# A change to a kernel

A Trainium2 kernel in raw Bass. Each change is traced through the code before it is run; then its result is given, and at the end why.

## The inputs

From the reference program:

~~~python
kernel_name = 'mk_macaron_d1_jaxref_r4_bab598'
_drawn_inputs = setup_inputs
def setup_inputs(seed: int=0):
    np.random.seed(seed)
    _w = jnp.asarray
    def _L0_attn_setup():
        import jax, jax.numpy as jnp
        import numpy as np
        import math
        HIDDEN = 512
        NUM_HEADS = 16
        HEAD_SIZE = HIDDEN // NUM_HEADS
        BATCH = 2
        SEQ = 512
        key = jax.random.key(seed)
        k_x, k_wq, k_bq, k_wo, k_bo = jax.random.split(key, 5)
        scale_in = 1.0 / math.sqrt(HIDDEN)
        return {'x': jax.random.normal(k_x, (BATCH, SEQ, HIDDEN), dtype=jnp.float32), 'Wqkv': jax.random.normal(k_wq, (HIDDEN, 3 * HIDDEN), dtype=jnp.float32) * scale_in, 'bqkv': jax.random.normal(k_bq, (3 * HIDDEN,), dtype=jnp.float32) * 0.01, 'Wo': jax.random.normal(k_wo, (HIDDEN, HIDDEN), dtype=jnp.float32) * scale_in, 'bo': jax.random.normal(k_bo, (HIDDEN,), dtype=jnp.float32) * 0.01}
    _L0_attn_in = _L0_attn_setup()
    def _L0_ffn_setup():
        import jax, jax.numpy as jnp
        import numpy as np
        B, S, D_IN, D_OUT = (4, 512, 512, 512)
        EPS = 1e-10
        key = jax.random.key(seed)
        kx, kw, kb = jax.random.split(key, 3)
        x = jax.random.normal(kx, (B, S, D_IN), dtype=jnp.float32)
        weight = jax.random.normal(kw, (D_OUT, D_IN), dtype=jnp.float32) * 0.02
        bias = jax.random.normal(kb, (D_OUT,), dtype=jnp.float32) * 0.02
        return {'x': x, 'weight': weight, 'bias': bias}
    _L0_ffn_in = _L0_ffn_setup()
    _d = {'L0_attn_x': _L0_attn_in['x'], 'L0_attn_Wqkv': _L0_attn_in['Wqkv'], 'L0_attn_bqkv': _L0_attn_in['bqkv'], 'L0_attn_Wo': _L0_attn_in['Wo'], 'L0_attn_bo': _L0_attn_in['bo'], 'L0_ffn_weight': _L0_ffn_in['weight'], 'L0_ffn_bias': _L0_ffn_in['bias']}
    _x0 = _d['L0_attn_x']
    _d['L0_attn_x'] = jax.random.normal(jax.random.fold_in(jax.random.key(seed), 1), (4, 1024, 512), dtype=_x0.dtype)
    del _x0
    return _d
def setup_inputs(seed=0):
    import zlib
    import numpy as np
    out = dict(_drawn_inputs(seed))
    spreads = {}
    factors = {'L0_attn_bqkv': 5.845, 'L0_attn_bo': 5.996}
    for name, (base, spread) in spreads.items():
        noise = np.random.default_rng([zlib.crc32(name.encode()), seed]).standard_normal(out[name].shape)
        drawn = base * np.exp(spread * noise) if base else spread * noise
        out[name] = jnp.asarray(drawn.astype(out[name].dtype))
    for name, factor in factors.items():
        out[name] = (out[name] * factor).astype(out[name].dtype)
    return out
~~~

## The kernel

This version passes the check below. Parts that the changes do not touch are left out, as marked.

~~~python
from contextlib import ExitStack
import concourse.bass as bass
from concourse import mybir
F32 = mybir.dt.float32
F32R = mybir.dt.float32r
BF16 = mybir.dt.bfloat16
ALU = mybir.AluOpType
ACT = mybir.ActivationFunctionType
AX = mybir.AxisListType.X
P = 128
B, S, D = 4, 1024, 512
HEADS, HD = 16, 32
TILES = S // P
KC = D // P
GROUPS = HEADS // 4
CW = 512
CHUNKS = S // CW
QPC = CW // P
# ... lines 19 to 22 left out
HI, LO = 0, 1
K_, Q_ = 0, 1
W_COLUMN = {K_: D, Q_: 0}
# ... lines 26 to 32 stand in the diff
    c, kb = (0, i) if i < QPC else (1, i - QPC)
    return c, kb, max(0, P * kb - CW * c)
def diagonal(i):
    c, kb, _ = step_of(i)
    return kb >= QPC * c
def maxima(b, g, c):
# ... lines 39 to 162 stand in the diff
        for word in text.split():
            if word in nxt:
                u = next(nxt[word], None)
                if u is not None:
                    out.append(u)
                continue
            kind, *at = word.split(".")
# ... lines 170 to 176 stand in the diff
        return out
    def rows(text, b, ended):
        parts = (text.split("|") + ["", "", ""])[:4]
# ... lines 180 to 190 stand in the diff
USES = [u for s in SLOTS for u in s.uses()]
assert len(USES) == len(set(USES))
SPLIT = {u: n for n, u in enumerate([u for u in USES if u[0] in ("T1", "T2", "T3", "P", "M")])}
TRANSPOSED = [u for u in USES if u[0] in ("T1", "T2", "T3")]
# ... lines 195 to 210 stand in the diff
        holder, at, full, freed = [None] * RING, 0, 0, 0
        def take(u, n):
            nonlocal at
# ... lines 214 to 219 left out
        def use(u):
            nonlocal full, freed
            take(u, 4 if u[0] == "A" else 1)
            full += 1
            self.full[u] = full
            if u[0] != "V":
                self.freed[u] = freed
                freed += len(self.of[u])
# ... lines 228 to 237 left out
def macaron_kernel(nc, x, wqkv, bqkv, wo, bo, wf, bf, out):
    with ExitStack() as ctx:
        def sb(name, shape, dt=F32):
            return ctx.enter_context(nc.sbuf_tensor(name, shape, dt))
        def sem(name):
            return ctx.enter_context(nc.semaphore(name))
        xt = sb("xt", [P, NX, D])
        wfT = sb("wfT", [P, KC, D], F32R)
# ... lines 246 to 253 stand in the diff
        kT = [sb(f"kT{n}", [P, 2, S], F32R) for n in range(2)]
# ... lines 255 to 262 stand in the diff
        ident = sb("ident", [P, P])
        ones = sb("ones", [P, P])
        onesr = sb("onesr", [P, P], F32R)
        hb = sb("hb", [P, D])
        bo2 = sb("bo2", [P, D])
        bqk = sb("bqk", [P, 3 * KC])
# ... lines 269 to 278 left out
        bank = [ctx.enter_context(nc.psum_tensor(f"bank{n}", [P, CW], F32)) for n in range(8)]
        accv, accs = bank[6], bank[7]
        ring_full, ring_free, v_done = sem("ring_full"), sem("ring_free"), sem("v_done")
# ... lines 282 to 285 left out
        accv_free, acc_free = sem("accv_free"), sem("acc_free")
        rec_done, norm_done = sem("rec_done"), sem("norm_done")
        o_hi, o_split = sem("o_hi"), sem("o_split")
        w_hi, w_split = sem("w_hi"), sem("w_split")
        w_raw = [sem(f"w_raw{n}") for n in range(RAW)]
        w_kept = [sem(f"w_kept{n}") for n in range(len(WEIGHTS))]
# ... lines 292 to 305 left out
        def full(u):
            return BANKS.full[u]
        def freed(u, i=0):
            return BANKS.freed[u] + i + 1
        def psum(u, i=0):
            return bank[BANKS.of[u][i]][:, :]
# ... lines 312 to 317 left out
        def step(b, n):
            return b * NSTEP + n
        def blocks(u):
            return psum(u).rearrange("p (k n) -> p k n", k=KC)
        def bias_of(j, g):
            return bqk[:, KC * (j == K_) + g:KC * (j == K_) + g + 1]
        def xw(kind, b, t):
            return ("X1" if kind in ("T1", "F1", "T2", "X1") else "X3", b, t)
        def x_tile(w):
            return xt[:, XAT[w] % NX, :]
        def loaded(w):
# ... lines 329 to 338 stand in the diff
            return [(slice(0, D), v[:, :, :])]
        def v_of(b, g, kb, h):
            if b % 2 and g == VG:
                return vx[:, kb, HD * h:HD * h + HD]
            return v[:, kb, P * g + HD * h:P * g + HD * h + HD]
        def source(w):
            if w[0] == "QK":
                at = W_COLUMN[w[2]] + P * w[1]
                return wqkv[:, at:at + P].rearrange("(k p) n -> p k n", p=P)
            if w[0] == "WO":
# ... lines 349 to 364 stand in the diff
            def load_x(w):
                kind, b, t = w
                if XAT[w] >= NX:
                    sp.wait_ge(x_out[XAT[w] % NX], 16 * (XAT[w] // NX))
                if kind == "X3":
                    sp.wait_ge(*stored(("X1", b, t)))
                sp.dma_start(x_tile(w), (x if kind == "X1" else xscr)[b, P * t:P * t + P, :])\
                    .then_inc(x_in[XAT[w] % NX], 16)
            def load_raw(n):
                w = WEIGHTS[n]
                if n >= RAW:
                    sp.wait_ge(w_split, n - RAW + 1)
                to = raw(n).rearrange("p (k n) -> p k n", k=KC) if w[0] == "QK" else raw(n)
                sp.dma_start(to, source(w)).then_inc(w_raw[n % RAW], 16)
            sp.dma_start(prob[:, 0, :, :], wf.rearrange("(k p) n -> p k n", p=P)).then_inc(set_wf, 16)
            load_x(("X1", 0, 0))
            sp.dma_start(hb[:, :], bf.partition_broadcast(P)).then_inc(set_b, 16)
# ... lines 382 to 391 left out
            def keep(n):
                sp.wait_ge(w_split, n + 1)
                sp.dma_start(wscr[n], home(WEIGHTS[n]).bitcast(F32)).then_inc(w_kept[n], 16)
            def load_qk(u):
                _, b, g, j, _ = u
# ... lines 397 to 399 left out
                sp.wait_ge(w_kept[n], 16)
                sp.wait_ge(ring_full, full(u))
                sp.dma_start(wqk[:, j, :, :, :].rearrange("p l k n -> p l (k n)").bitcast(F32), wscr[n])\
                    .then_inc(wqk_in[j], 16)
            def rows(u):
                _, b, g, c = u
                sp.wait_ge(ring_free, freed(u))
                for part in (HI, LO):
                    sp.dma_start(mneg[part:P:HD, c, :].bitcast(F32), mrow[:, c, part, :].bitcast(F32))\
                        .then_inc(mrow_in[c], 16)
            def load(w):
                kind, b = w[0], w[1]
# ... lines 412 to 418 stand in the diff
                elif kind == "LV":
                    sp.wait_ge(ring_full, full(("O", b - 1, TILES - 1)))
                    for k in range(KC):
                        sp.wait_ge(w_kept[WAT["WV", k]], 16)
                        sp.dma_start(wvo[:, :, k, :].bitcast(F32), wscr[WAT["WV", k]]).then_inc(wv_in, 16)
            def store(u):
                kind, b, t = u
                w = xw(kind, b, t)
                if kind == "T2":
                    sp.wait_ge(xb_done[1], tile(b, t))
                    sp.dma_start(xscr[b, P * t:P * t + P, :], x_tile(w)).then_inc(x_out[XAT[w] % NX], 16)
                else:
# ... lines 431 to 443 stand in the diff
                    if u[0] == "M":
                        rows(u)
# ... lines 446 to 452 stand in the diff
        def _(pool):
            nc.gpsimd.memset(ident[:, :], 0.0).then_inc(set_pool, 1)
            nc.gpsimd.memset(mask[:, :], 0.0).then_inc(set_pool, 1)
            nc.gpsimd.memset(ones[:, :], 1.0).then_inc(set_pool, 1)
# ... lines 457 to 466 left out
            nc.gpsimd.tensor_scalar(hb[:, :], hb[:, :], 0.5, 0.0, ALU.mult, ALU.add).then_inc(set_hb, 1)
            pool.wait_ge(set_hb, 1)
            def weights(n):
                to = home(WEIGHTS[n])
                pool.wait_ge(w_hi, n + 1)
                nc.gpsimd.tensor_tensor(to[:, LO, :], raw(n), to[:, HI, :].bitcast(F32), ALU.subtract).then_inc(w_split, 1)
# ... lines 473 to 479 left out
            def add_bias(u):
                kind, b, t = u
                l = int(kind[1]) - 1
                to = x_tile(xw(kind, b, t))
                pool.wait_ge(hn_done[l], tile(b, t))
# ... lines 485 to 493 stand in the diff
                if s.step is not None:
                    i = s.step % STEPS
                    if diagonal(i):
                        n = step(b, s.step)
                        off = step_of(i)[2]
                        part = prob[:, n % 2, :, off:off + P]
                        pool.wait_ge(s_exp, 4 * n + 4)
# ... lines 501 to 509 stand in the diff
                        rsqrt(u[1], 2, u[2])
                for u in (SLOTS[k + 2].uses() if k + 2 < len(SLOTS) else []):
                    if u[0] == "T1":
                        rsqrt(u[1], 0, u[2])
# ... lines 514 to 521 stand in the diff
            setup = [("setup", k) for k in range(SETUP_USES)]
            dve.wait_ge(set_wf, 16)
            nc.vector.tensor_reduce(small[:, 0:1], wn.rearrange("p k n -> p (k n)"), AX, ALU.add,
                                    apply_absolute_value=True).then_inc(set_dve, 1)
            dve.wait_ge(ring_full, 1)
            nc.vector.tensor_scalar(small[:, 1:2], psum(setup[0])[:, 0:1], 1.0 / (D * D), None, ALU.mult).then_inc(ring_free, 1)
            dve.wait_ge(ring_free, 1)
            nc.vector.tensor_scalar(small[:, 2:3], small[:, 1:2], EPS_FFN, 0.5, ALU.add, ALU.mult).then_inc(set_dve, 1)
            nc.vector.tensor_scalar(small[:, 5:6], small[:, 1:2], 0.5, None, ALU.mult).then_inc(set_dve, 1)
            dve.wait_ge(set_dve, 3)
            nc.vector.tensor_scalar(small[:, 3:4], small[:, 2:3], -1.0, None, ALU.mult).then_inc(set_dve, 1)
# ... lines 533 to 536 left out
            nc.vector.scalar_tensor_tensor(flat[1], flat[0], small[:, 2:3], flat[1], ALU.is_gt, ALU.subtract)\
                .then_inc(set_dve, 1)
# ... lines 539 to 545 stand in the diff
                nc.vector.tensor_copy(wfT[:, k, :], psum(setup[1 + k])).then_inc(ring_free, 1)
            dve.wait_ge(ring_full, 6)
            nc.vector.tensor_tensor(bo2[:, :], psum(setup[5]), bo2[:, :], ALU.add).then_inc(ring_free, 1)
            def stats(w, l):
                _, b, t = w
                s = st6[:, l, t % 2, :]
                nc.vector.bn_stats(s, x_tile(w)).then_inc(st_done[l], 1)
                dve.wait_ge(st_done[l], tile(b, t))
                nc.vector.bn_aggr(mv[:, l, t, :], s).then_inc(mv_done[l], 1)
            def normal(u):
# ... lines 556 to 558 left out
                if k >= 2:
                    dve.wait_ge(ring_full, full(TRANSPOSED[k - 2]))
# ... lines 561 to 570 left out
            def residual(u, l):
                kind, b, t = u
                dve.wait_ge(ring_full, full(u))
                to = x_tile(xw(kind, b, t))
                if l == 1:
                    dve.wait_ge(*loaded(xw(kind, b, t)))
                    nc.vector.tensor_tensor(to, psum(u), to, ALU.add).then_inc(ring_free, 1)
                else:
                    dve.wait_ge(xb_done[l], tile(b, t))
                    nc.vector.scalar_tensor_tensor(to, psum(u), small[:, 5:6], to, ALU.mult, ALU.add).then_inc(ring_free, 1)
            def maximum(u):
                _, b, g, qb, kc = u
                c, r = qb // QPC, qb % QPC
                dve.wait_ge(ring_full, full(u))
                for h in range(4):
                    at = 4 * h + r
                    if kc < c:
                        nc.vector.tensor_reduce(mst[:, 1, at:at + 1], psum(u, h), AX, ALU.max).then_inc(ring_free, 1)
# ... lines 589 to 591 left out
                    if turn >= 2:
                        dve.wait_ge(ring_free, freed(*REDUCED_AT[turn - 2]))
                    nc.vector.tensor_tensor_reduce(junk[:, turn % 2, 0:n], psum(u, h)[:, 0:n], mask[:, CW - n:CW],
                                                   1.0, -3e38, ALU.add, ALU.max, mst[:, 2 * c, at:at + 1])\
                        .then_inc(ring_free, 1)
                if u == maxima(b, g, 1)[-1]:
# ... lines 598 to 616 stand in the diff
                    maximum(u)
                elif kind == "P":
                    _, b, g, j, c = u
                    to = (kT, qT)[j][g % 2][:, :, CW * c:CW * c + CW]
                    low(u, to[:, LO, :], psum(u), to[:, HI, :], (bias_of(j, g), ALU.add))
                elif kind == "M":
                    c = u[3]
                    low(u, mrow[:, c, LO, :], psum(u)[0:4 * QPC, 0:P], mrow[:, c, HI, :], (-1.0, ALU.mult))
                elif kind == "T2":
# ... lines 626 to 643 stand in the diff
                        for part in INVERT_BEFORE.get(i, []):
                            n = CHUNKS * g - 1
                            invert(*((b, n) if n >= 0 else (b - 1, NCH - 1)), part)
# ... lines 647 to 657 stand in the diff
                        dve.wait_ge(*loaded(w))
                        stats(w, 0)
# ... lines 660 to 663 left out
        def _(act):
            act.wait_ge(set_pool, 6)
            nc.scalar.activation(small[:, 6:7], ones[:, 0:1], ACT.Exp).then_inc(set_act, 1)
            nc.scalar.activation(small[:, 7:8], ones[:, 0:1], ACT.Identity).then_inc(set_act, 1)
            act.wait_ge(set_b, 48)
            def high(u):
                kind, b = u[0], u[1]
# ... lines 671 to 679 stand in the diff
                    i = nc.scalar.activation(mrow[:, u[3], HI, :], psum(u)[0:4 * QPC, 0:P], ACT.Identity, scale=-1.0)
# ... lines 681 to 687 stand in the diff
                act.wait_ge(ring_full, full(u))
                if b and t == 0:
                    act.wait_ge(value_done, step(b - 1, STEPS * VG))
                parts = v_parts(b)
                for at, to in parts:
                    i = nc.scalar.activation(to[:, t, :], psum(u)[:, at], ACT.Identity)
                i.then_inc(v_done, 1)
# ... lines 695 to 703 stand in the diff
                if at:
                    act.wait_ge(norm_done, at)
# ... lines 706 to 725 stand in the diff
                if u in SPLIT:
                    high(u)
                elif u[0] == "V":
                    keep_values(u)
            for k, s in enumerate(SLOTS):
                b = s.b
# ... lines 732 to 762 stand in the diff
        @block.tensor
        def _(pe):
            def bank_free(u, i=0):
# ... lines 766 to 768 left out
                if w[0] == "S":
                    pe.wait_ge(s_exp, 4 * step(w[1], w[2]) + n + 1)
                elif w[0] == "V":
                    pe.wait_ge(v_done, VALUES[w] + 1)
                else:
                    pe.wait_ge(ring_free, freed(w, n))
            setup = [("setup", k) for k in range(SETUP_USES)]
            pe.wait_ge(set_pool, 6)
            pe.wait_ge(set_dve, 1)
            nc.tensor.matmul(psum(setup[0])[:, 0:1], ones[:, :], small[:, 0:1], start=True, stop=True).then_inc(ring_full, 1)
            pe.wait_ge(set_dve, 6)
            for k in range(KC):
# ... lines 781 to 783 left out
                t.then_inc(ring_full, 1)
            pe.wait_ge(set_pool, 7)
# ... lines 786 to 792 stand in the diff
                terms = [(k, x, y) for k in range(KC) for x, y in ((HI, HI), (LO, HI), (HI, LO))]
                for n, (k, x, y) in enumerate(terms):
                    m = nc.tensor.matmul(psum(u), left(x, k), right(y, k), start=(n == 0), stop=(n == len(terms) - 1))
                m.then_inc(ring_full, 1)
            def use(u):
# ... lines 798 to 800 left out
                if kind in ("T1", "T2", "T3"):
                    t = u[2]
                    pe.wait_ge(hn_done[int(kind[1]) - 1], tile(b, t))
                    for k in range(KC):
                        m = nc.tensor.transpose(psum(u)[:, P * k:P * k + P], hn[:, TURN[u] % 2, P * k:P * k + P], ident[:, :])
                    m.then_inc(ring_full, 1)
# ... lines 807 to 813 stand in the diff
                                                 start=(k == 0 and part == HI), stop=(k == KC - 1 and part == LO))
                    m.then_inc(ring_full, 1)
                elif kind == "O":
# ... lines 817 to 823 stand in the diff
                    if b >= 2:
                        pe.wait_ge(wv_in, 16 * KC * (b - 1))
                    else:
                        pe.wait_ge(w_split, WAT["WV", KC - 1] + 1)
                    products(u, lambda x, k: hT[:, x, k, P * t:P * t + P], lambda y, k: wvo[:, y, k, :])
                elif kind == "P":
                    _, b, g, j, c = u
                    if g == 0:
                        pe.wait_ge(ring_free, freed(("T2", b, QPC * c + QPC - 1)))
                    if b or g:
                        pe.wait_ge(wqk_in[j], 16 * (group(b, g) - 1))
                    else:
                        pe.wait_ge(w_split, WAT["QK", g, j] + 1)
                    products(u, lambda x, k: wqk[:, j, x, k, :], lambda y, k: hT[:, y, k, CW * c:CW * c + CW])
                elif kind == "A":
                    _, b, g, qb, kc = u
# ... lines 840 to 842 left out
                    for term, (x, y) in enumerate(((HI, HI), (LO, HI), (HI, LO))):
                        for h in range(4):
                            if term == 0:
                                bank_free(u, h)
                            row = slice(HD * h, HD * h + HD)
# ... lines 848 to 850 left out
                elif kind == "M":
                    _, b, g, c = u
# ... lines 853 to 858 left out
            def scores(b, n):
                g, i = n // STEPS, n % STEPS
                c, kb, off = step_of(i)
                off = min(off, 2 * P)
                u = ("S", b, n)
                for term, (x, y) in enumerate(((HI, HI), (LO, HI), (HI, LO))):
                    for h in range(4):
                        if term == 0:
                            bank_free(u, h)
                        row = slice(HD * h, HD * h + HD)
# ... lines 869 to 872 left out
                for h in range(4):
                    row = slice(HD * h, HD * h + 2)
                    m = nc.tensor.matmul(psum(u, h)[:, off:CW], onesr[row, :], mneg[row, c, off:CW], start=False, stop=True)
                m.then_inc(s_full, 1)
            def values(b, n):
                g, i = n // STEPS, n % STEPS
                c, kb, off = step_of(i)
                at = step(b, n)
                if kb == 0 and at:
                    pe.wait_ge(accv_free, b * NCH + CHUNKS * g + c)
                if n == 0:
                    pe.wait_ge(v_done, TILES * (b + 1))
                if diagonal(i):
                    pe.wait_ge(masked, 2 * QPC * (b * GROUPS + g) + i % QPC + (QPC if c else 0) + 1)
                else:
                    pe.wait_ge(s_exp, 4 * at + 4)
                for h in range(4):
                    m = nc.tensor.matmul(accv[HD * h:HD * h + HD, off:CW], v_of(b, g, kb, h),
                                         prob[:, at % 2, h, off:CW], start=(kb == 0), stop=(kb == QPC * (c + 1) - 1))
                m.then_inc(value_done, 1)
            def sums(b, n):
                g, i = n // STEPS, n % STEPS
                c, kb, off = step_of(i)
                at = step(b, n)
                if kb == 0 and at:
                    pe.wait_ge(acc_free, b * NCH + CHUNKS * g + c)
                for h in range(4):
                    m = nc.tensor.matmul(accs[HD * h:HD * h + HD, off:CW], ones[:, 0:HD], prob[:, at % 2, h, off:CW],
                                         start=(kb == 0), stop=(kb == QPC * (c + 1) - 1))
# ... lines 902 to 924 stand in the diff
    import numpy as _np
    import concourse.bacc as _bacc
# ... lines 927 to 930 left out
    for name in _INS:
        a = _np.ascontiguousarray(inputs[name])
        arrays[f"in_{name}_dram"] = a
        args.append(nc.dram_tensor(f"in_{name}_dram", a.shape, _mybir.dt.from_np(a.dtype), kind="ExternalInput").ap())
    for i, (shape, dtype) in enumerate(_OUTS):
        dt = _mybir.dt.from_np(_np.dtype(dtype))
        args.append(nc.dram_tensor(f"out_{i}_dram", shape, dt, kind="ExternalOutput").ap())
# ... lines 938 to 941 left out
~~~

## The check

Each version is built for the chip and then run in the instruction-level simulator with its race detector on. The run must end, and the outputs must be finite and agree with the reference within bounds. A version can fail by a data race, a semaphore race, a deadlock, NaN or inf, wrong values, a read of memory that it has not written, or a refusal by the build. The simulator fills memory that was never written with NaN and refuses most reads of bytes that still belong to an earlier tile.

## Change 1, to the kernel above

~~~diff
--- before.py
+++ after.py
@@ -26,7 +26,7 @@
 STEPS = QPC + 2 * QPC
 NSTEP = STEPS * GROUPS
 NCH = CHUNKS * GROUPS
-NO = 2
+NO = 11
 NX = 7
 VG = GROUPS - 1
 def step_of(i):
@@ -39,124 +39,145 @@
     return [("A", b, g, QPC * c + r, kc) for r in range(QPC) for kc in range(c + 1)]
 def pieces(b, g):
     return [("P", b, g, K_, 0), ("P", b, g, Q_, 0), ("P", b, g, K_, 1), ("P", b, g, Q_, 1)]
-STEP_ROWS = (
-    "M P | | | X3.2",
-    " | | P O.0 | X3.3",
-    " | A | O.1",
-    "P | A | ",
-    " | A | O.2 T3.0 | X3.4",
-    "P | A | F2.0 T3.1",
-    "M | A | O.3 F2.1 T3.2 | X3.5",
-    " | A | F2.2 O.4 A",
-    " | A | O.5 T3.3 | X3.6",
-    " | A | F2.3 T3.4 O.6 | X3.7",
-    " | A | F2.4 T3.5 A",
-    " | A | O.7 F2.5",
-    "M P | | T3.6 | LV",
-    " | | P F2.6 T3.7",
-    " | A | F2.7",
-    "P | A | ",
-    " | A | ",
-    "P | A | ",
-    "M | A | ",
-    " | A | A",
-    " | A | ",
-    " | A | A | X1.0",
-    " | A | | X1.1",
-    " | A | | X1.2",
-    "M P | | | X1.3",
-    " | | P",
-    "P | A | T1.0 | X1.4",
-    "P | A | F1.0 T1.1 | X1.5",
-    " | A | F1.1 T1.2 | X1.6",
-    " | A | F1.2 T1.3 T2.0",
-    "M | A | F1.3 T1.4 T2.1",
-    " | A | F1.4 T1.5 T2.2 A | X1.7",
-    " | A | F1.5 T1.6 T2.3",
-    " | A | F1.6 T1.7 T2.4 A",
-    " | A | F1.7 T2.5",
-    " | A | T2.6",
+GROUP0_ROWS = (
+    "P | A | LO",
+    "P | A",
+    "M | A",
+    "P | A | X3.0",
+    "P | A | X3.1",
+    "O.0 | A | X3.2",
+    "O.1 | A",
+    "M T3.0 O.2 | A | X3.3",
+    "F2.0 | A",
+    "T3.1 O.3 | A | X3.4",
+    "F2.1 | A",
+    "O.4 | A",
+)
+GROUP1_ROWS = (
+    "P | A",
+    "T3.2 P | A",
+    "M F2.2 | A",
+    "P | A | X3.5",
+    "P | A",
+    "T3.3 O.5 | A | X3.6",
+    "F2.3 | A",
+    "M T3.4 O.6 | A | X3.7",
+    "F2.4 | A",
+    "T3.5 O.7 | A",
+    "T3.6 F2.5 | A | LV",
+    "T3.7 F2.6 | A",
+)
+GROUP2_ROWS = (
+    "P | A | X1.0",
+    "P | A | X1.1",
+    "M F2.7 | A | X1.2",
+    "T1.0 P | A | X1.3",
+    "T1.1 F1.0 P | A | X1.4",
+    "T1.2 F1.1 | A | X1.5",
+    "T2.0 T1.3 F1.2 | A | X1.6",
+    "M T2.1 T1.4 F1.3 | A | X1.7",
+    "T2.2 T1.5 F1.4 | A",
+    "T2.3 T1.6 F1.5 | A",
+    "T2.4 T1.7 F1.6 | A",
+    "T2.5 F1.7 | A",
 )
 GROUP3_ROWS = (
-    "M | | T2.7 V.0",
-    "P | | V.1",
-    "P | | V.2",
-    " | A | V.3",
-    " | A | V.4",
-    "P | A | V.5",
-    "P | A | V.6",
-    " | | V.7",
-    "M | A | A | LO",
-    " | A | A",
-    " | A | A | X3.0",
-    " | A | A | X3.1",
+    "T2.6 P | A",
+    "T2.7 P | A",
+    "M V.0 | A",
+    "P | A",
+    "P | A",
+    "V.1 | A",
+    "V.2 | A",
+    "M V.3 | A",
+    "V.4 | A",
+    "V.5 | A",
+    "V.6 | A",
+    "V.7 | A",
+)
+FIRST_ROWS = (
+    "P | A",
+    "P | A | | W",
+    "M | A",
+    "P | A | | W",
+    "P | A",
+    "V.4 | A | | W",
+    "V.5 | A",
+    "M V.6 | A | | W",
+    "V.7 | A",
+    " | A | | W",
+    " | A",
+    " | A | | W",
 )
 LAST_ROWS = (
-    "M | | | ",
+    " | A",
+    " | A",
+    "M",
     "",
     "",
-    "",
-    " | | | X3.0",
-    " | | | X3.1",
-    " | | | X3.2",
-    " | | O.0 | X3.3",
-    " | | O.1 | X3.4",
-    " | | O.2 T3.0 | X3.5",
-    " | | O.3 F2.0 T3.1 | X3.6",
-    " | | F2.1 T3.2",
+    " | | X3.0",
+    " | | X3.1",
+    "O.0 | | X3.2",
+    "O.1 | | X3.3",
+    "T3.0 O.2",
+    "F2.0 | | X3.4",
+    "T3.1 O.3 | | X3.5",
 )
 TAIL_ROWS = (
-    "F2.2 T3.3",
+    "T3.2 F2.1 | | X3.6",
+    "T3.3 F2.2 | | X3.7",
     "F2.3",
-    "O.4 | | | X3.7",
+    "O.4",
     "O.5",
-    "O.6 T3.4",
-    "O.7 F2.4 T3.5",
-    "F2.5 T3.6",
-    "F2.6 T3.7",
+    "T3.4 O.6",
+    "T3.5 F2.4",
+    "T3.6 F2.5 O.7",
+    "F2.6",
+    "T3.7",
     "F2.7",
 )
 HEAD_ROWS = (
-    "",
-    "",
-    "T1.0",
-    "F1.0 T1.1",
-    "F1.1 T1.2",
-    "F1.2 T1.3 T2.0",
-    "F1.3 T1.4 T2.1 | | | X1.7",
-    "F1.4 T1.5 T2.2",
-    "F1.5 T1.6 T2.3",
-    "F1.6 T1.7 T2.4",
-    "F1.7 P T2.5",
-    "P T2.6",
-    "T2.7 V.0",
-    "A V.1",
-    "A P",
-    "A P",
-    "A V.2",
-    "M A V.3",
-    "A V.4",
-    "A V.5",
-    "A V.6",
-    "A V.7",
-    "A",
-    "A",
-    "A",
+    " | | | W",
+    " | | | W",
+    "T1.0 | | | W",
+    "T1.1 F1.0 | | | W",
+    "T1.2 F1.1 | | | W",
+    "T2.0 T1.3 F1.2 | | | W",
+    "T2.1 T1.4 F1.3 | | X1.7",
+    "T2.2 T1.5 F1.4 | | | W",
+    "T2.3 T1.6 F1.5",
+    "T2.4 T1.7 F1.6 P | | | W",
+    "T2.5 F1.7 P",
+    "T2.6 | A",
+    "T2.7 V.0 | A",
+    "P | A",
+    "P | A",
+    "M V.1 | A | | W",
+    "V.2 | A A",
+    "V.3 | A A A | | W",
 )
-INVERT_BEFORE = {1: [0], 2: [1], 3: [2, 3]}
+INVERT_BEFORE = {1: [0], 2: [1], 3: [2], 4: [3]}
 INVERT_FIRST = {5: [0], 6: [1], 7: [2], 8: [3]}
 INVERT_LAST = {5: [0, 1], 6: [2, 3]}
+WEIGHTS = [("QK", 0, K_), ("QK", 0, Q_)] + [("WV", k) for k in range(KC)] + \
+    [("QK", g, j) for g in (1, 2, 3) for j in (K_, Q_)] + [("WO", g) for g in range(KC)]
+WAT = {w: n for n, w in enumerate(WEIGHTS)}
+DIRECT = 6
+RAW = 4
+KEPT = 3
 class Slot:
     def __init__(self, b, step, row, rows):
         self.b, self.step, self.row = b, step, row
-        self.first, self.second, self.third, self.loads = rows
+        self.whole, self.blocks, self.loads, weights = rows
+        self.weights = [n for _, n in weights]
     def uses(self):
-        return self.first + self.second + self.third
+        return self.whole + self.blocks
 def plan():
     nxt = {
         "P": iter([u for b in range(B) for g in range(GROUPS) for u in pieces(b, g)]),
         "A": iter([u for b in range(B) for g in range(GROUPS) for c in range(CHUNKS) for u in maxima(b, g, c)]),
         "M": iter([("M", b, g, c) for b in range(B) for g in range(GROUPS) for c in range(CHUNKS)]),
+        "W": iter([("W", n) for n in range(len(WEIGHTS))]),
     }
     def words(text, b, ended):
         out = []
@@ -170,7 +191,7 @@
             of = ended if kind in ("O", "T3", "F2", "X3") else b + 1
             if kind in ("LV", "LO"):
                 of = b
-                if not (1 if kind == "LV" else 0) <= b < B - 1:
+                if b < 1 or (kind == "LV" and b == B - 1):
                     continue
             if 0 <= of < B:
                 out.append((kind, of, *[int(a) for a in at]))
@@ -180,11 +201,12 @@
         return [words(part, b, ended) for part in parts]
     slots = [Slot(-1, None, q, rows(text, -1, -1)) for q, text in enumerate(HEAD_ROWS)]
     for b in range(B):
-        for n, text in enumerate(STEP_ROWS):
-            slots.append(Slot(b, n, None, rows(text, b, b - 1)))
-        last = b + 1 == B
-        for n, text in enumerate(LAST_ROWS if last else GROUP3_ROWS):
-            slots.append(Slot(b, len(STEP_ROWS) + n, None, rows(text, b, b)))
+        first = FIRST_ROWS if b == 0 else GROUP0_ROWS
+        last = LAST_ROWS if b == B - 1 else GROUP3_ROWS
+        for n, text in enumerate(first + GROUP1_ROWS + GROUP2_ROWS + last):
+            ended = b if last is LAST_ROWS and n >= STEPS * VG else b - 1
+            own = b - 1 if first is FIRST_ROWS and n < STEPS else b
+            slots.append(Slot(b, n, None, rows(text, own, ended)))
     slots += [Slot(B, None, q, rows(text, B, B - 1)) for q, text in enumerate(TAIL_ROWS)]
     return slots
 SLOTS = plan()
@@ -195,16 +217,13 @@
 TURN = {u: n for n, u in enumerate(TRANSPOSED)}
 VALUES = {u: n for n, u in enumerate([u for u in USES if u[0] == "V"])}
 OUTPUTS = [u for u in USES if u[0] == "O"]
+HEAVY = [u for u in USES if u[0] in ("F1", "F2", "O")]
+HAT = {u: n for n, u in enumerate(HEAVY)}
 SETUP_USES = 6
 RING = 6
 XLOADS = [("X1", 0, t) for t in range(NX)] + [w for s in SLOTS for w in s.loads if w[0] in ("X1", "X3")]
 XAT = {w: n for n, w in enumerate(XLOADS)}
 assert len(XAT) == 2 * B * TILES
-WEIGHTS = [("QK", 0, K_), ("QK", 0, Q_)] + [("WV", k) for k in range(KC)] + \
-    [("QK", g, j) for g in (1, 2, 3) for j in (K_, Q_)] + [("WO", g) for g in range(KC)]
-WAT = {w: n for n, w in enumerate(WEIGHTS)}
-DIRECT = 6
-RAW = 8
 class Banks:
     def __init__(self):
         self.of, self.held, self.full, self.freed = {}, {}, {}, {}
@@ -246,8 +265,7 @@
         wqk = sb("wqk", [P, 2, 2, KC, P], F32R)
         wvo = sb("wvo", [P, 2, KC, D], F32R)
         hT = sb("hT", [P, 2, KC, S], F32R)
-        hts = sb("hts", [P, 2, KC, P], F32R)
-        ots = sb("ots", [P, 2, KC, P], F32R)
+        hts = [sb(f"hts{n}", [P, 2, KC, P], F32R) for n in range(2)]
         hn = sb("hn", [P, 2, D])
         v = sb("v", [P, TILES, D])
         vx = sb("vx", [P, TILES, P])
@@ -255,8 +273,7 @@
         qT = [sb(f"qT{n}", [P, 2, S], F32R) for n in range(2)]
         mneg = sb("mneg", [P, CHUNKS, CW], F32R)
         prob = sb("prob", [P, 2, 4, CW])
-        o = sb("o", [P, GROUPS, S])
-        o32 = sb("o32", [P, NO, CW])
+        o = sb("o", [P, NO, CW])
         rec = sb("rec", [P, CW])
         junk = sb("junk", [P, 2, CW], BF16)
         mask = sb("mask", [P, CW], BF16)
@@ -329,10 +346,24 @@
             return x_in[XAT[w] % NX], 16 * (XAT[w] // NX + 1)
         def stored(w):
             return x_out[XAT[w] % NX], 16 * (XAT[w] // NX + 1)
+        def taker(u):
+            return ({"T1": "F1", "T3": "F2"}[u[0]], u[1], u[2])
         def split_tile(u):
-            if u[0] == "T1" and u[1] == 0 and u[2] % 2:
-                return ots
-            return hts
+            return hts[HAT[u] % 2]
+        def chunk(b, n):
+            return o[:, (b * NCH + n) % NO, :]
+        def output_runs(u):
+            _, b, t = u
+            c, r = t // QPC, t % QPC
+            at = [(b * NCH + CHUNKS * g + c) % NO for g in range(GROUPS)]
+            runs, g = [], 0
+            while g < GROUPS:
+                n = 1
+                while g + n < GROUPS and at[g + n] == at[g] + CHUNKS * n:
+                    n += 1
+                runs.append((g, n, o[:, at[g]:at[g] + CHUNKS * (n - 1) + 1:CHUNKS, P * r:P * r + P]))
+                g += n
+            return runs
         def v_parts(b):
             if b % 2:
                 return [(slice(0, VG * P), v[:, :, 0:VG * P]), (slice(VG * P, D), vx[:, :, :])]
@@ -349,16 +380,17 @@
                 return wo[P * w[1]:P * w[1] + P, :]
             return wqkv[P * w[1]:P * w[1] + P, 2 * D:3 * D]
         def raw(n):
-            m = n % RAW
-            return o[:, m // 2, CW * (m % 2):CW * (m % 2) + CW]
+            return o[:, NO - RAW + n % RAW, :]
         def home(w):
             n = WAT[w]
             if w[0] == "QK" and w[1] == 0:
                 return wqk[:, w[2], :, :, :].rearrange("p l k n -> p l (k n)")
             if w[0] == "WV":
                 return wvo[:, :, w[1], :]
-            m = (n - DIRECT) % 4
-            return (kT, qT)[m // 2][1][:, m % 2, :].rearrange("p (l n) -> p l n", l=2)
+            m = (n - DIRECT) % KEPT
+            if m == 0:
+                return vx[:, :, :].bitcast(F32R).rearrange("p (l t) n -> p l (t n)", l=2)
+            return o[:, NO - RAW - 2 * m:NO - RAW - 2 * m + 2, :].bitcast(F32R)
         block = ctx.enter_context(nc.Block())
         @block.sync
         def _(sp):
@@ -412,7 +444,7 @@
                 if kind in ("X1", "X3"):
                     load_x(w)
                 elif kind == "LO":
-                    sp.wait_ge(ring_full, full(("V", b + 1, TILES - 1)))
+                    sp.wait_ge(ring_full, full(("V", b, TILES - 1)))
                     for g in range(KC):
                         sp.wait_ge(w_kept[WAT["WO", g]], 16)
                         sp.dma_start(wvo[:, :, g, :].bitcast(F32), wscr[WAT["WO", g]]).then_inc(wo_in, 16)
@@ -431,13 +463,16 @@
                     sp.wait_ge(ring_free, freed(u))
                     sp.dma_start(out[b, P * t:P * t + P, :], x_tile(w)).then_inc(x_out[XAT[w] % NX], 16)
             for k, s in enumerate(SLOTS):
+                for u in s.uses():
+                    if u[0] == "T2":
+                        store(u)
                 for u in SLOTS[k - 1].uses() if k else []:
-                    if u[0] in ("T2", "F2"):
+                    if u[0] == "F2":
                         store(u)
-                if s.b < 0 and s.row < len(WEIGHTS):
-                    keep(s.row)
-                    if s.row + RAW < len(WEIGHTS):
-                        load_raw(s.row + RAW)
+                for n in SLOTS[k - 1].weights if k else []:
+                    keep(n)
+                    if n + RAW < len(WEIGHTS):
+                        load_raw(n + RAW)
                 for w in s.loads:
                     load(w)
                 for u in s.uses():
@@ -446,7 +481,8 @@
                     elif u[0] == "P" and u[4] == CHUNKS - 1:
                         load_qk(u)
             for u in SLOTS[-1].uses():
-                store(u)
+                if u[0] == "F2":
+                    store(u)
             for n in range(NX):
                 sp.wait_ge(x_out[n], 16 * len(XLOADS[n::NX]))
         @block.gpsimd
@@ -485,9 +521,11 @@
                 nc.gpsimd.tensor_tensor(to, to, (bo2 if l == 1 else hb)[:, :], ALU.add).then_inc(xb_done[l], 1)
             def split_output(u):
                 _, b, t = u
+                to = split_tile(u)
                 pool.wait_ge(o_hi, OUTPUTS.index(u) + 1)
-                nc.gpsimd.tensor_tensor(ots[:, LO, :, :], o[:, :, P * t:P * t + P], ots[:, HI, :, :].bitcast(F32),
-                                        ALU.subtract).then_inc(o_split, 1)
+                for g, n, of in output_runs(u):
+                    i = nc.gpsimd.tensor_tensor(to[:, LO, g:g + n, :], of, to[:, HI, g:g + n, :].bitcast(F32), ALU.subtract)
+                i.then_inc(o_split, 1)
             for k, s in enumerate(SLOTS):
                 b = s.b
                 after = SLOTS[k + 1].uses() if k + 1 < len(SLOTS) else []
@@ -501,9 +539,6 @@
                         nc.gpsimd.affine_select(out=part, in_=part, compare_op=ALU.is_ge, fill=0.0, base=0,
                                                 pattern=[[0, 4], [1, P]], channel_multiplier=-1).then_inc(masked, 1)
                 for u in s.uses():
-                    if u in TURN:
-                        add_bias(u)
-                for u in s.uses():
                     if u[0] == "F1":
                         rsqrt(u[1], 1, u[2])
                     elif u[0] == "O":
@@ -514,8 +549,11 @@
                 for u in after:
                     if u[0] == "O":
                         split_output(u)
-                if b < 0 and s.row < len(WEIGHTS):
-                    weights(s.row)
+                for u in after:
+                    if u in TURN:
+                        add_bias(u)
+                for n in s.weights:
+                    weights(n)
         @block.vector
         def _(dve):
             wn, wt = prob[:, 0, :, :], prob[:, 1, :, :]
@@ -539,7 +577,7 @@
             dve.wait_ge(set_b, 48)
             dve.wait_ge(set_pool, 6)
             for k in range(KC):
-                nc.vector.tensor_scalar(o32[:, 0, P * k:P * k + P], ones[:, :], bqk[:, 2 * KC + k:2 * KC + k + 1], None,
+                nc.vector.tensor_scalar(o[:, 0, P * k:P * k + P], ones[:, :], bqk[:, 2 * KC + k:2 * KC + k + 1], None,
                                         ALU.mult).then_inc(set_dve, 1)
             for k in range(KC):
                 dve.wait_ge(ring_full, 2 + k)
@@ -598,19 +636,13 @@
                     dve.wait_ge(ring_free, freed(u, 3))
                     nc.vector.tensor_tensor(mcol[:, :], mst[:, 1, :], mst[:, 2, :], ALU.max).then_inc(mcol_done, 1)
             def invert(b, n, part):
-                g, c = n // CHUNKS, n % CHUNKS
                 if part == 0:
                     dve.wait_ge(acc_free, b * NCH + n + 1)
                 at = slice(P * part, P * part + P)
                 nc.vector.reciprocal(rec[:, at], rec[:, at]).then_inc(rec_done, 1)
                 if part == 3:
                     dve.wait_ge(rec_done, 4 * (b * NCH + n + 1))
-                    if b and n < CHUNKS:
-                        dve.wait_ge(o_split, (b - 1) * TILES + QPC * (c + 1))
-                    if b == 0 and n < CHUNKS:
-                        dve.wait_ge(w_split, len(WEIGHTS))
-                    nc.vector.tensor_tensor(o[:, g, CW * c:CW * c + CW], o32[:, (b * NCH + n) % NO, :], rec[:, :], ALU.mult)\
-                        .then_inc(norm_done, 1)
+                    nc.vector.tensor_tensor(chunk(b, n), chunk(b, n), rec[:, :], ALU.mult).then_inc(norm_done, 1)
             def use(u):
                 kind, b = u[0], u[1]
                 if kind == "A":
@@ -626,18 +658,18 @@
                     at = slice(P * u[2], P * u[2] + P)
                     low(u, hT[:, LO, :, at], blocks(u), hT[:, HI, :, at])
                 elif kind in ("T1", "T3"):
-                    to = split_tile(u)
+                    to = split_tile(taker(u))
                     low(u, to[:, LO, :, :], blocks(u), to[:, HI, :, :])
                 elif kind in ("F1", "O", "F2"):
-                    l = {"F1": 0, "O": 1, "F2": 2}[kind]
-                    residual(u, l)
-                    if l < 2:
-                        dve.wait_ge(ring_free, freed(u))
-                        stats(xw(kind, b, u[2]), l + 1)
+                    residual(u, {"F1": 0, "O": 1, "F2": 2}[kind])
             for k, s in enumerate(SLOTS):
                 b = s.b
-                for u in s.first:
+                for u in s.uses():
                     use(u)
+                for u in s.uses():
+                    if u[0] in ("F1", "O"):
+                        dve.wait_ge(ring_free, freed(u))
+                        stats(xw(*u), 1 if u[0] == "F1" else 2)
                 if s.step is not None:
                     g, i = s.step // STEPS, s.step % STEPS
                     if b or g:
@@ -647,11 +679,9 @@
                     last = (b, g) == (B - 1, GROUPS - 1)
                     for part in (INVERT_LAST if last else INVERT_FIRST).get(i, []):
                         invert(b, CHUNKS * g, part)
-                elif b == B and s.row == 1:
+                elif b == B and s.row == 0:
                     for part in range(4):
                         invert(B - 1, NCH - 1, part)
-                for u in s.second + s.third:
-                    use(u)
                 for u in (SLOTS[k + 2].uses() if k + 2 < len(SLOTS) else []):
                     if u[0] == "T1":
                         w = xw(*u)
@@ -671,9 +701,6 @@
                 act.wait_ge(ring_full, full(u))
                 if kind == "P":
                     _, b, g, j, c = u
-                    if (b, g) == (0, 1):
-                        for n in range(len(WEIGHTS) - 4, len(WEIGHTS)):
-                            act.wait_ge(w_kept[n], 16)
                     i = nc.scalar.activation((kT, qT)[j][g % 2][:, HI, CW * c:CW * c + CW], psum(u), ACT.Identity,
                                              bias=bias_of(j, g))
                 elif kind == "M":
@@ -681,7 +708,10 @@
                 elif kind == "T2":
                     i = nc.scalar.activation(hT[:, HI, :, P * u[2]:P * u[2] + P], blocks(u), ACT.Identity)
                 else:
-                    i = nc.scalar.activation(split_tile(u)[:, HI, :, :], blocks(u), ACT.Identity)
+                    at = HAT[taker(u)]
+                    if at >= 2:
+                        act.wait_ge(ring_full, full(HEAVY[at - 2]))
+                    i = nc.scalar.activation(split_tile(taker(u))[:, HI, :, :], blocks(u), ACT.Identity)
                 i.then_inc(hi_done, 1)
             def keep_values(u):
                 _, b, t = u
@@ -695,9 +725,13 @@
             def evacuate_values(b, n):
                 at = b * NCH + n
                 if at >= NO:
-                    act.wait_ge(norm_done, at - NO + 1)
+                    pb, pn = (at - NO) // NCH, (at - NO) % NCH
+                    act.wait_ge(o_split, pb * TILES + QPC * (pn % CHUNKS + 1))
+                elif at == CHUNKS + 1:
+                    for w in range(DIRECT, len(WEIGHTS)):
+                        act.wait_ge(w_kept[w], 16)
                 act.wait_ge(value_done, step(b, n // 2 * STEPS + (QPC, STEPS)[n % 2]))
-                nc.scalar.activation(o32[:, at % NO, :], accv[:, :], ACT.Identity).then_inc(accv_free, 1)
+                nc.scalar.activation(chunk(b, n), accv[:, :], ACT.Identity).then_inc(accv_free, 1)
             def evacuate_sums(b, n):
                 at = b * NCH + n
                 act.wait_ge(step_used, step(b, n // 2 * STEPS + (QPC, STEPS)[n % 2]))
@@ -706,20 +740,24 @@
                 nc.scalar.activation(rec[:, :], accs[:, :], ACT.Identity).then_inc(acc_free, 1)
             def high_weights(n):
                 act.wait_ge(w_raw[n % RAW], 16 * (n // RAW + 1))
-                if n >= DIRECT + 4:
-                    act.wait_ge(w_kept[n - 4], 16)
+                if n >= DIRECT + KEPT:
+                    act.wait_ge(w_kept[n - KEPT], 16)
+                elif n == DIRECT + 1:
+                    act.wait_ge(ring_full, SETUP_USES)
                 nc.scalar.activation(home(WEIGHTS[n])[:, HI, :], raw(n), ACT.Identity).then_inc(w_hi, 1)
             def high_output(u):
                 _, b, t = u
-                at = OUTPUTS.index(u)
-                if at:
-                    act.wait_ge(ring_full, full(OUTPUTS[at - 1]))
+                at = HAT[u]
+                if at >= 2:
+                    act.wait_ge(ring_full, full(HEAVY[at - 2]))
                 act.wait_ge(norm_done, b * NCH + (NCH - 1 if t < QPC else NCH))
-                nc.scalar.activation(ots[:, HI, :, :], o[:, :, P * t:P * t + P], ACT.Identity).then_inc(o_hi, 1)
-            def exponentials(b, n, heads):
+                for g, n, of in output_runs(u):
+                    i = nc.scalar.activation(split_tile(u)[:, HI, g:g + n, :], of, ACT.Identity)
+                i.then_inc(o_hi, 1)
+            def exponentials(b, n):
                 off = step_of(n % STEPS)[2]
                 at = step(b, n)
-                for h in heads:
+                for h in range(4):
                     nc.scalar.activation(prob[:, at % 2, h, off:CW], psum(("S", b, n), h)[:, off:CW], ACT.Exp, scale=SCALE)\
                         .then_inc(s_exp, 1)
             def evacuated(u):
@@ -732,31 +770,25 @@
                 ended = None
                 if s.step is not None:
                     g, i = s.step // STEPS, s.step % STEPS
+                    if i == 1 and (b or g):
+                        n = CHUNKS * g - 1
+                        ended = (b, n) if n >= 0 else (b - 1, NCH - 1)
+                    if i == QPC + 1:
+                        ended = (b, CHUNKS * g)
+                elif b == B and s.row == 0:
+                    ended = (B - 1, NCH - 1)
+                if ended is not None:
+                    evacuate_values(*ended)
+                    evacuate_sums(*ended)
+                if s.step is not None:
                     act.wait_ge(s_full, step(b, s.step) + 1)
                     if step(b, s.step) >= 2:
                         act.wait_ge(step_used, step(b, s.step) - 1)
-                    exponentials(b, s.step, (0, 1))
-                    if i == 0 and (b or g):
-                        n = CHUNKS * g - 1
-                        ended = (b, n) if n >= 0 else (b - 1, NCH - 1)
-                    if i == QPC:
-                        ended = (b, CHUNKS * g)
-                elif b == B and s.row == 0:
-                    ended = (B - 1, NCH - 1)
-                for u in s.first:
+                    exponentials(b, s.step)
+                for u in s.uses():
                     evacuated(u)
-                if s.step is not None:
-                    exponentials(b, s.step, (2, 3))
-                if ended is not None:
-                    evacuate_values(*ended)
-                for u in s.second:
-                    evacuated(u)
-                if ended is not None:
-                    evacuate_sums(*ended)
-                for u in s.third:
-                    evacuated(u)
-                if b < 0 and s.row < len(WEIGHTS):
-                    high_weights(s.row)
+                for n in s.weights:
+                    high_weights(n)
                 for u in (SLOTS[k + 1].uses() if k + 1 < len(SLOTS) else []):
                     if u[0] == "O":
                         high_output(u)
@@ -786,7 +818,7 @@
             pe.wait_ge(set_dve, 6 + KC)
             pe.wait_ge(set_wo, 16)
             for k in range(KC):
-                m = nc.tensor.matmul(psum(setup[5]), o32[:, 0, P * k:P * k + P], v[:, k, :], start=(k == 0),
+                m = nc.tensor.matmul(psum(setup[5]), o[:, 0, P * k:P * k + P], v[:, k, :], start=(k == 0),
                                      stop=(k == KC - 1))
             m.then_inc(ring_full, 1)
             def products(u, left, right):
@@ -807,7 +839,7 @@
                 elif kind in ("F1", "F2"):
                     turned = ("T" + ("1" if kind == "F1" else "3"), b, u[2])
                     pe.wait_ge(ring_free, freed(turned))
-                    h = split_tile(turned)
+                    h = split_tile(u)
                     for k in range(KC):
                         for part in (HI, LO):
                             m = nc.tensor.matmul(psum(u), h[:, part, k, :], wfT[:, k, :],
@@ -817,7 +849,7 @@
                     t = u[2]
                     pe.wait_ge(wo_in, 16 * KC * min(b + 1, B - 1))
                     pe.wait_ge(o_split, OUTPUTS.index(u) + 1)
-                    products(u, lambda x, k: ots[:, x, k, :], lambda y, k: wvo[:, y, k, :])
+                    products(u, lambda x, k: split_tile(u)[:, x, k, :], lambda y, k: wvo[:, y, k, :])
                 elif kind == "V":
                     t = u[2]
                     pe.wait_ge(ring_free, freed(("T2", b, t)))
@@ -902,23 +934,17 @@
                 m.then_inc(step_used, 1)
             for s in SLOTS:
                 b, n = s.b, s.step
+                if b == B and s.row == 0:
+                    values(B - 1, NSTEP - 1)
+                    sums(B - 1, NSTEP - 1)
                 if n is not None:
                     scores(b, n)
-                done = None
+                for u in s.uses():
+                    use(u)
                 if n is not None and step(b, n):
                     done = (b, n - 1) if n else (b - 1, NSTEP - 1)
-                elif b == B and s.row == 0:
-                    done = (B - 1, NSTEP - 1)
-                for u in s.first:
-                    use(u)
-                if done is not None:
                     values(*done)
-                for u in s.second:
-                    use(u)
-                if done is not None:
                     sums(*done)
-                for u in s.third:
-                    use(u)
 _INS = ["L0_attn_x", "L0_attn_Wqkv", "L0_attn_bqkv", "L0_attn_Wo", "L0_attn_bo", "L0_ffn_weight", "L0_ffn_bias"]
 _OUTS = [((4, 1024, 512), "float32")]
 def kernel(**inputs):
~~~

### Trace

1. Hunks in order.
- `NO` 2→11.
- The schedule tables are rewritten with `FIRST_ROWS` for b=0. `INVERT_BEFORE` spreads over four slots. `RAW` goes 8→4, and `KEPT = 3` is new.
- `Slot` now has whole/blocks/loads/weights, and "W" words place the weight splits.
- `plan` passes `own`.
- `HEAVY`/`HAT` are new.
- `hts` becomes two tiles and `ots` goes away. `o` becomes [P, 11, 512] and `o32` goes away.
- `output_runs` is new, and `raw` and `home` are re-addressed.
- SP stores T2 in its own slot and takes keeps from the previous slot.
- Pool moves `add_bias` and `weights`.
- DVE runs every use first, then stats, then inverts. The reciprocal's product is in place.
- ACT evacuates first, then exponentiates four heads.
- PE order is scores, uses, values, sums.

2. Space. `o`+`o32` was 16384+4096 = 20480 bytes per partition and is now 11·2048 = 22528, so growth is 2048. The two `hts` tiles equal the old `hts`+`ots` (8192). The printed tiles sum to about 199200 bytes against about 212992 usable. Some small tiles are left out. The margin is not within 5 KiB on what is printed.

3. Does `o` alias live weights? Raw tiles use slots 7..10. `home` uses vx for m=0, slots 5..6 for m=1 and slots 3..4 for m=2. Chunks 0, 1, 2 go to slots 0, 1, 2. Chunk 3 meets `elif at == CHUNKS + 1`, which waits for `w_kept[6..15]`. Each keep follows `w_split`, so raw reads are over as well. The setup product reads slot 0 on PE before any `value_done`, and chunk 0's evacuation waits on `value_done`.

4. Reuse of `o` slots at chunk 11 (b=1, n=3): pb=0 and pn=0, so the wait is `o_split` ≥ 4. It runs in group 2, slot 1. O.0..O.3 of batch 0 sit in group 0 rows 5, 6, 7, 9. Chunk 19 needs 12, which is batch 1's first four. Both are reached earlier, and the Pool read is covered by `o_split`.

5. Weights: can a split wait for a keep that SP has not reached? "W" counts are ten in HEAD (rows 0-5, 7, 9, 15, 17) and six in FIRST (rows 1, 3, ..., 11), making 16. n=9 in row 17 waits for `w_kept[6]`, and keep(6) is issued in slot 8. Raw load n=4 follows keep(0) in slot 1, with `w_split` ≥ 1. `load_qk` for n=6 comes in HEAD row 13, and for n=9 in FIRST row 4 with its keep in FIRST row 0. No cycle arises here.

6. Does LO overwrite `wvo` while the WV keeps still read it? LO waits `w_kept` of WO, n=12..15. The Trainium skill's DMA page says a later descriptor's completion on one queue means earlier ones have finished reading. The WV keeps are earlier on the same SP queue, in equally shaped transfers. That read is over.

7. The `hts` pair. A write for taker index `at` waits for `HEAVY[at-2]`. In group 0 the order is O0, O1, O2, F2.0, O3, F2.1, O4. T3.0 has index 3 and waits for O1 in row 6. O3 has index 4 and waits for O2 in row 7. The tightest place is TAIL row 7, "T3.6 F2.5 O.7": T3.6's taker waits for F2.5 in the same row. PE can run F2.5 without ACT's T3.6, because it needs only T3.5's freed count. It proceeds.

8. Counts of maxima: HEAD has 10 "A" words, fifteen group tables have 12 each, and LAST has 2, giving 192 = 16·12. M words come to one before batch 0's steps and fall at rows 2 and 7, always after the maxima they need. P words are four per group. These agree.

9. V of batch 0. HEAD holds V.0 (row 12), V.1 (row 15), V.2 (row 16) and V.3 (row 17). The other four are in FIRST: `"V.4 | A | | W"` in row 5, V.5 in row 6, V.6 in row 7, V.7 in row 8. With `own = b - 1` for b=0 and n < 12, own is -1. Then `of = ... else b + 1` gives batch 0, so these are V(0,4)..V(0,7) in step slots 5..8. Does anything on PE need them earlier?

10. PE's loop, in step slot 0: `scores(0, 0)` and uses. `step(0,0)` is 0, so there are no values. In step slot 1: scores(0,1), the uses P and A, then `done = (0, 0)` and `values(0, 0)`. That function has:
`if n == 0: pe.wait_ge(v_done, TILES * (b + 1))`,
which is `v_done` ≥ 8. The hunks leave this line alone.

11. What can `v_done` reach at that point? The printed increment is `i.then_inc(v_done, 1)` in `keep_values`, once per V after its last part. ACT waits there on `ring_full` of that V, which comes from PE's product. PE has issued V.0..V.3, so `v_done` stops at 4. The bank wait `v_done, VALUES[w] + 1` confirms the unit of one per V. V.4 lies in PE's slot 5, behind the wait in slot 1 on the same in-order stream. PE stops for ever at `v_done` ≥ 8.

12. Can another engine free it? ACT passes slot 1's exponentials, then waits for scores of a later slot and for `step_used`. DVE waits for `ring_full`. SP and Pool produce no `v_done`. In data terms step 0 needs only key block 0, but the wait asks for all eight tiles. For b=1 the same wait asks 16, with all V in batch 0's GROUP3 rows, so only batch 0 is affected.

13. Could a fault be met earlier? Up to step slot 1 the setup tiles, the hts pair, X1.7's load (T2.0 stored in row 5, load in row 6) and the slot-0 read were all ordered by the waits above. Setup lines left out are not judged. The strided `output_runs` operands stay within one partition row at a whole-slot step, so they are legal.

14. Weighing: the one fault found is certain on every schedule. PE is expected to wait in values(0, 0) for eight value tiles, four of which it would produce itself four to seven slots later. A hang is forecast, ahead of any output comparison.

Verdict before the run: it deadlocks (chance of passing: 3 in 100).

### Result

The version deadlocked.

~~~text
DeadlockException: Deadlock detected!
simulate(): machine quiescent with 18 timeline(s) still parked — deadlock:
  core 0 I-140: parked on SemWait { wait: SyncWait { sync_type: semaphore, id: 101, ant_name: Some("ring_free"), wait_mode: sem_ge_imm, wait_value: Some(86), wait_reg: None }, receive_overhead_ns: 0 }
  core 0 I-1903: parked on SemWait { wait: SyncWait { sync_type: semaphore, id: 103, ant_name: Some("hi_done"), wait_mode: sem_ge_imm, wait_value: Some(24), wait_reg: None }, receive_overhead_ns: 7 }
  core 0 I-4800: parked on SemWait { wait: SyncWait { sync_type: semaphore, id: 104, ant_name: Some("s_full"), wait_mode: sem_ge_imm, wait_value: Some(3), wait_reg: None }, receive_overhead_ns: 4 }
  core 0 I-7327: parked on SemWait { wait: SyncWait { sync_type: semaphore, id: 102, ant_name: Some("v_done"), wait_mode: sem_ge_imm, wait_value: Some(8), wait_reg: None }, receive_overhead_ns: 12 }
  core 0 I-778: parked on SemWait { wait: SyncWait { sync_type: semaphore, id: 105, ant_name: Some("s_exp"), wait_mode: sem_ge_imm, wait_value: Some(12), wait_reg: None }, receive_overhead_ns: 35 }
[cut]
~~~

## Trying a fix

Steps 10 and 11 found it: the parked `v_done` 8 is `values(0, 0)`. `s_full` 3 and `s_exp` 12 are ACT and Pool at step 2, behind PE. The message is cut. Waiting per key block, as group 0 reads it, keeps the late V rows.

~~~diff
--- before.py
+++ after.py
@@ -913,6 +913,6 @@
                 if kb == 0 and at:
                     pe.wait_ge(accv_free, b * NCH + CHUNKS * g + c)
-                if n == 0:
-                    pe.wait_ge(v_done, TILES * (b + 1))
+                if g == 0:
+                    pe.wait_ge(v_done, TILES * b + kb + 1)
                 if diagonal(i):
                     pe.wait_ge(masked, 2 * QPC * (b * GROUPS + g) + i % QPC + (QPC if c else 0) + 1)
~~~

`values(0, 0)` now needs one value tile, which HEAD supplies. Key block 4 is first read by `values(0, 8)` in slot 9, after V.4 in slot 5; V.7 in slot 8 precedes `values(0, 11)`. Group 0 covers all eight blocks, so later groups need no wait. ACT raises `v_done` in order, so counting fewer creates no semaphore race. Space is unchanged. The hang may have hidden a later fault in the rewritten schedule, which is the main risk. Chance of passing: 80 in 100.

The patched version passed the check.

The pass confirms that, once `values` waits per key block, no second fault shows on the simulated schedule; no hunk was tested alone, and the patched version was not run on a chip. The patch cures the hang: each read still follows its value tile, and the late V rows stay. It gives up no part of the change and orders nothing beyond the reads. The printed code shows no second place to mend.

## Why change 1 failed

Before the change all eight V words stood in `HEAD_ROWS`, so the cumulative wait at `n == 0` was met by work PE had already issued. The rule, from the code: a wait may not need an increment that depends on later work of the same in-order stream. The Trainium skill's page "PSUM — Partial Sum Buffer" says matmuls start and complete in program order, so a chip would hang too (not run).

The trace in hindsight. The trace's forecast was right, and by the true cause; steps 9 to 11 decided it.

Step 12, "DVE waits for `ring_full`", is likely false: the message shows a park on `hi_done` at 24. The split uses number 21 in `HEAD_ROWS`, then P, P and M of slots 0 to 2, so 24 is the M of slot 2, whose `low` runs on DVE. The lines of `low` are left out and the message names no engine.

Step 2's total and step 13's setup rested on left-out lines. The patched version keeps the tiles, tables and setup of the change, and its pass settles those doubts, the one about the setup for the simulator only.

To carry over. When a schedule table moves producers past the start of their consumers on the same in-order engine, recompute each cumulative wait at its first slot: count the increments already issued there, and check that no missing one depends on work behind the wait.
